# Expert-phase gate/up waits on the tensor engine, and a re-ordered pipeline tail that splits the last expert's hidden and down products into halves

A Trainium2 kernel in raw Bass, reviewed for correctness before it was run.

## The reference

~~~python
import numpy as np
import jax
import jax.numpy as jnp
def _softmax(x, axis=-1):
    return jax.nn.softmax(x, axis=axis)
def _gelu(x):
    return jax.nn.gelu(x, approximate=True)
def _silu(x):
    return jax.nn.silu(x)
def _sigmoid(x):
    return jax.nn.sigmoid(x)
def _layernorm(x, axis=-1, eps=1e-05):
    m = jnp.mean(x, axis=axis, keepdims=True)
    v = jnp.var(x, axis=axis, keepdims=True)
    return (x - m) / jnp.sqrt(v + eps)
def _scatter_add(tgt, idx, src, axis=0):
    return tgt.at[idx].add(src)
def _segment_sum(src, seg, n):
    return jax.ops.segment_sum(src, seg, n)
kernel_name = 'mk_prb_d1_jaxref_r2_dfc1ee'
def setup_inputs(seed: int=0):
    np.random.seed(seed)
    _w = jnp.asarray
    def _L0_attn_setup():
        import jax, jax.numpy as jnp
        import numpy as np
        import math
        NUM_RFS = 512
        DIM = 512
        OUT_DIM = 512
        B, S = (4, 1024)
        def _rfs(xw, ab, AB, gs):
            dot_products = jnp.einsum('...d,rd->...r', xw, ab[:, None] * gs)
            correction = (0.5 * jnp.sum(xw * xw, axis=-1))[..., None] * (ab * ab)
            return 1.0 / math.sqrt(NUM_RFS) * AB * jnp.exp(dot_products - correction)
        key = jax.random.key(seed)
        k1, k2, k3, k4 = jax.random.split(key, 4)
        x = jax.random.normal(k1, (B, S, DIM), dtype=jnp.float32) * 0.03
        input_weights = jax.random.normal(k2, (OUT_DIM, DIM), dtype=jnp.float32) * 0.03
        xis = jax.random.uniform(k3, (NUM_RFS,), dtype=jnp.float32) * 0.5
        proj_matrix = jax.random.normal(k4, (NUM_RFS, DIM), dtype=jnp.float32)
        return {'x': x, 'input_weights': input_weights, 'xis': xis, 'proj_matrix': proj_matrix}
    _L0_attn_in = _L0_attn_setup()
    def _L0_ffn_setup():
        import jax, jax.numpy as jnp
        import numpy as np
        B, S, H = (2, 256, 512)
        E, I = (64, 256)
        K = 8
        G, TG = (8, 4)
        SCALE = 2.5
        T = B * S
        CAP = 256
        def _moe_forward(x, router_w, gate_w, up_w, down_w, shared_gate_w, shared_up_w, shared_down_w):
            b, s, h = x.shape
            tokens = x.reshape(-1, h)
            t = tokens.shape[0]
            logits = tokens @ router_w
            scores = jax.nn.sigmoid(logits)
            eg = E // G
            group_scores = scores.reshape(t, G, eg).max(axis=-1)
            _, sel_groups = jax.lax.top_k(group_scores, TG)
            group_mask = jnp.zeros((t, G), bool).at[jnp.arange(t)[:, None], sel_groups].set(True)
            expert_mask = jnp.repeat(group_mask, eg, axis=1)
            masked_scores = jnp.where(expert_mask, scores, 0.0)
            topk_w, topk_idx = jax.lax.top_k(masked_scores, K)
            topk_w = topk_w / jnp.clip(topk_w.sum(-1, keepdims=True), 1e-09)
            topk_w = topk_w * SCALE
            flat_e = topk_idx.reshape(-1)
            onehot = jax.nn.one_hot(flat_e, E, dtype=jnp.int32)
            prior = jnp.cumsum(onehot, axis=0) - onehot
            pos = jnp.take_along_axis(prior, flat_e[:, None], axis=1)[:, 0]
            valid = (pos < CAP).astype(tokens.dtype)
            pos_c = jnp.minimum(pos, CAP - 1)
            tidx = jnp.repeat(jnp.arange(t), K)
            dispatch = jnp.zeros((E, CAP, h), tokens.dtype)
            dispatch = dispatch.at[flat_e, pos_c].add(tokens[tidx] * valid[:, None])
            g = jnp.einsum('ech,ehi->eci', dispatch, gate_w)
            u = jnp.einsum('ech,ehi->eci', dispatch, up_w)
            expert_out = jnp.einsum('eci,eih->ech', jax.nn.silu(g) * u, down_w)
            gathered = expert_out[flat_e, pos_c]
            contrib = gathered * (topk_w.reshape(-1) * valid)[:, None]
            output = jnp.zeros((t, h), tokens.dtype).at[tidx].add(contrib)
            sg = jax.nn.silu(tokens @ shared_gate_w) * (tokens @ shared_up_w)
            output = output + sg @ shared_down_w
            return output.reshape(b, s, h)
        key = jax.random.key(seed)
        ks = jax.random.split(key, 9)
        s_h = 1.0 / np.sqrt(H)
        s_i = 1.0 / np.sqrt(I)
        return {'x': jax.random.normal(ks[0], (B, S, H), jnp.float32), 'router_w': jax.random.normal(ks[1], (H, E), jnp.float32) * s_h, 'gate_w': jax.random.normal(ks[2], (E, H, I), jnp.float32) * s_h, 'up_w': jax.random.normal(ks[3], (E, H, I), jnp.float32) * s_h, 'down_w': jax.random.normal(ks[4], (E, I, H), jnp.float32) * s_i, 'shared_gate_w': jax.random.normal(ks[5], (H, I), jnp.float32) * s_h, 'shared_up_w': jax.random.normal(ks[6], (H, I), jnp.float32) * s_h, 'shared_down_w': jax.random.normal(ks[7], (I, H), jnp.float32) * s_i}
    _L0_ffn_in = _L0_ffn_setup()
    _d = {'L0_attn_x': _L0_attn_in['x'], 'L0_attn_input_weights': _L0_attn_in['input_weights'], 'L0_attn_xis': _L0_attn_in['xis'], 'L0_attn_proj_matrix': _L0_attn_in['proj_matrix'], 'L0_ffn_router_w': _L0_ffn_in['router_w'], 'L0_ffn_gate_w': _L0_ffn_in['gate_w'], 'L0_ffn_up_w': _L0_ffn_in['up_w'], 'L0_ffn_down_w': _L0_ffn_in['down_w'], 'L0_ffn_shared_gate_w': _L0_ffn_in['shared_gate_w'], 'L0_ffn_shared_up_w': _L0_ffn_in['shared_up_w'], 'L0_ffn_shared_down_w': _L0_ffn_in['shared_down_w']}
    _x0 = _d['L0_attn_x']
    _d['L0_attn_x'] = jax.random.normal(jax.random.fold_in(jax.random.key(seed), 1), (4, 2048, 512), dtype=_x0.dtype)
    del _x0
    return _d
def reference(L0_attn_x, L0_attn_input_weights, L0_attn_xis, L0_attn_proj_matrix, L0_ffn_router_w, L0_ffn_gate_w, L0_ffn_up_w, L0_ffn_down_w, L0_ffn_shared_gate_w, L0_ffn_shared_up_w, L0_ffn_shared_down_w):
    def _L0_attn_ref(x, input_weights, xis, proj_matrix):
        import jax, jax.numpy as jnp
        import numpy as np
        import math
        NUM_RFS = 512
        DIM = 512
        OUT_DIM = 512
        B, S = (4, 1024)
        def _rfs(xw, ab, AB, gs):
            dot_products = jnp.einsum('...d,rd->...r', xw, ab[:, None] * gs)
            correction = (0.5 * jnp.sum(xw * xw, axis=-1))[..., None] * (ab * ab)
            return 1.0 / math.sqrt(NUM_RFS) * AB * jnp.exp(dot_products - correction)
        ab = xis
        AB = jnp.exp(xis)
        weights = _rfs(input_weights, ab, AB, proj_matrix)
        feats = _rfs(x, ab, AB, proj_matrix)
        return jnp.einsum('bsr,or->bso', feats, weights)
    def _L0_ffn_ref(x, router_w, gate_w, up_w, down_w, shared_gate_w, shared_up_w, shared_down_w):
        import jax, jax.numpy as jnp
        import numpy as np
        B, S, H = (2, 256, 512)
        E, I = (64, 256)
        K = 8
        G, TG = (8, 4)
        SCALE = 2.5
        T = B * S
        CAP = 256
        def _moe_forward(x, router_w, gate_w, up_w, down_w, shared_gate_w, shared_up_w, shared_down_w):
            b, s, h = x.shape
            tokens = x.reshape(-1, h)
            t = tokens.shape[0]
            logits = tokens @ router_w
            scores = jax.nn.sigmoid(logits)
            eg = E // G
            group_scores = scores.reshape(t, G, eg).max(axis=-1)
            _, sel_groups = jax.lax.top_k(group_scores, TG)
            group_mask = jnp.zeros((t, G), bool).at[jnp.arange(t)[:, None], sel_groups].set(True)
            expert_mask = jnp.repeat(group_mask, eg, axis=1)
            masked_scores = jnp.where(expert_mask, scores, 0.0)
            topk_w, topk_idx = jax.lax.top_k(masked_scores, K)
            topk_w = topk_w / jnp.clip(topk_w.sum(-1, keepdims=True), 1e-09)
            topk_w = topk_w * SCALE
            flat_e = topk_idx.reshape(-1)
            onehot = jax.nn.one_hot(flat_e, E, dtype=jnp.int32)
            prior = jnp.cumsum(onehot, axis=0) - onehot
            pos = jnp.take_along_axis(prior, flat_e[:, None], axis=1)[:, 0]
            valid = (pos < CAP).astype(tokens.dtype)
            pos_c = jnp.minimum(pos, CAP - 1)
            tidx = jnp.repeat(jnp.arange(t), K)
            dispatch = jnp.zeros((E, CAP, h), tokens.dtype)
            dispatch = dispatch.at[flat_e, pos_c].add(tokens[tidx] * valid[:, None])
            g = jnp.einsum('ech,ehi->eci', dispatch, gate_w)
            u = jnp.einsum('ech,ehi->eci', dispatch, up_w)
            expert_out = jnp.einsum('eci,eih->ech', jax.nn.silu(g) * u, down_w)
            gathered = expert_out[flat_e, pos_c]
            contrib = gathered * (topk_w.reshape(-1) * valid)[:, None]
            output = jnp.zeros((t, h), tokens.dtype).at[tidx].add(contrib)
            sg = jax.nn.silu(tokens @ shared_gate_w) * (tokens @ shared_up_w)
            output = output + sg @ shared_down_w
            return output.reshape(b, s, h)
        return _moe_forward(x, router_w, gate_w, up_w, down_w, shared_gate_w, shared_up_w, shared_down_w)
    x = L0_attn_x
    xn = _layernorm(x, axis=-1)
    x = x + _L0_attn_ref(xn, L0_attn_input_weights, L0_attn_xis, L0_attn_proj_matrix) + _L0_ffn_ref(xn, L0_ffn_router_w, L0_ffn_gate_w, L0_ffn_up_w, L0_ffn_down_w, L0_ffn_shared_gate_w, L0_ffn_shared_up_w, L0_ffn_shared_down_w)
    return x
_drawn_inputs = setup_inputs
def setup_inputs(seed=0):
    import zlib
    import numpy as np
    out = dict(_drawn_inputs(seed))
    spreads = {}
    factors = {'L0_ffn_router_w': 2.97,
     'L0_ffn_gate_w': 2.981,
     'L0_ffn_up_w': 2.79,
     'L0_ffn_down_w': 2.794}
    for name, (base, spread) in spreads.items():
        noise = np.random.default_rng([zlib.crc32(name.encode()), seed]).standard_normal(out[name].shape)
        drawn = base * np.exp(spread * noise) if base else spread * noise
        out[name] = jnp.asarray(drawn.astype(out[name].dtype))
    for name, factor in factors.items():
        out[name] = (out[name] * factor).astype(out[name].dtype)
    return out
~~~

## The kernel before

This version passed the check below.

Parts that the change does not touch are left out, as marked.

~~~python
from contextlib import ExitStack
import concourse.bass as bass
from concourse import mybir
ALU = mybir.AluOpType
ACT = mybir.ActivationFunctionType
F32 = mybir.dt.float32
F32R = mybir.dt.float32r
BF16 = mybir.dt.bfloat16
I32 = mybir.dt.int32
U32 = mybir.dt.uint32
AX_X = mybir.AxisListType.X
P = 128
H = 512
HB = H // P
TOKENS = 8192
GROUP = 512
J = GROUP // P
GROUPS = TOKENS // GROUP
E = 64
EG = 8
RG = E // EG
TOP_GROUPS = 4
K = 8
CAP = 256
CB = CAP // P
I = 256
IB = I // P
SCALE = 2.5
EPS = 1e-5
RSQRT_SEED = 0x5F3759DF
SLOTS = E * CAP
SPARE = CAP
SQ = 32
STD = 3
XN_STD = 32 * STD
XN_QUAD = 16 * (HB + P // SQ)
ROW = H + E
GU = 2 * HB * I
DN = IB * H
BLOCKS = TOKENS // P
CHUNK = 4
CHUNKS = E // CHUNK
E_COLS = slice(48, 48 + CAP)
WARM = 26
# ... lines 45 to 55 left out
def four(i, k):
    return Turn(i + k // 2, k % 2, 1 - k // 2)
def at_least(eng, sem, value):
    if not (isinstance(value, int) and value <= 0):
        eng.wait_ge(sem, value)
def build(nc, x, iw, xis, proj, router_w, gate_w, up_w, down_w, sgate_w, sup_w, sdown_w, out):
    with ExitStack() as ctx:
        def sb(name, shape, dt=F32):
            return ctx.enter_context(nc.sbuf_tensor(name, shape, dt))
        def ps(name, shape):
            return ctx.enter_context(nc.psum_tensor(name, shape, F32))
        def sem(name):
            return ctx.enter_context(nc.semaphore(name))
        rows = nc.dram_tensor("rows", [TOKENS + SPARE, ROW], F32).ap()
        counts_d = nc.dram_tensor("counts_d", [E, 1 + BLOCKS, P], BF16).ap()
# ... lines 71 to 142 left out
        jump = sb("jump", [1 + BLOCKS, CHUNK, P], BF16)
        past = sb("past", [1 + BLOCKS, CHUNK, CAP], BF16)
        sign_sum = sb("sign_sum", [P, CHUNK, CB])
        slot_token = sb("slot_token", [P, CHUNK, CB])
        slot_spare = sb("slot_spare", [P, CHUNK, CB])
        raw = [sb(f"raw{b}", [P, GU + DN]) for b in range(2)]
        slot_cols = sb("slot_cols", [P, E * CB], U32)
        slot_w = [sb(f"slot_w{q}", [P, CB]) for q in range(4)]
        router_raw = gate_a[:, 0:HB * E].rearrange("p (c e) -> p c e", c=HB)
        xn_quarters = xn[:].rearrange("p j h -> p (j h)").rearrange("p (b j c) -> p b j c", b=HB, j=J)
        quad = raw[1][:, 0:J * H]
        quad_blocks = quad.rearrange("p (k i c) -> p c k i", i=SQ, c=HB)
        xt_whole = raw[0][:, 0:HB * GROUP].rearrange("p (c t) -> p c t", c=HB)
        square = hid
        iw_raw = raw[1][:, 0:HB * (H + 1)].rearrange("p (c d) -> p c d", c=HB)
        shared_raw = raw[0][:, 0:GU].rearrange("p (m h i) -> p m h i", m=2, h=HB)
        shared_first = outs[1][:, 0, :].rearrange("p (m i) -> p m i", m=2)
        router_first = outs[1][:, 1, 0:E]
        zeros = outs[0][:].rearrange("p a h -> p (a h)")[:, 0:ROW]
        xe = [xbuf[b][:].rearrange("p j h -> p (j h)")[:, 0:CB * ROW].rearrange("p (c h) -> p c h", c=CB)
              for b in range(2)]
        egu_hi = [proj_hi[:].rearrange("p a b -> p (a b)"), sgu_hi[:, :]]
        egu_lo = [proj_lo[:].rearrange("p a b -> p (a b)"), sgu_lo[:, :]]
        egu_raw = [raw[b][:, 0:GU].rearrange("p (a q i) -> p a i q", q=P, i=IB) for b in range(2)]
        edn_hi = [sdn_hi[:, :], feat_hi[:, 0:IB, :].rearrange("p a b -> p (a b)")]
        edn_lo = [sdn_lo[:, :], feat_lo[:, 0:IB, :].rearrange("p a b -> p (a b)")]
        ptr = ps("ptr", [P, 2, 512])
        pmm2 = ps("pmm", [P, 2, 512])
        pout2 = ps("pout", [P, 2, 512])
        pmm = [pmm2[:, b, :] for b in range(2)]
        pout = [pout2[:, b, :] for b in range(2)]
        plp = ps("plp", [P, 2, 512])
        plog = plp[:, 0, :]
        ppos = plp[:, 1, :]
        plook = [t.rearrange("p (e c t) -> p e c t", e=2, c=CB) for t in (plog, ppos)]
        pdot = [pmm[0], pmm[1], pout[0], pout[1]]
        ptr_e = ptr[:].rearrange("p a b -> p (a b)").rearrange("p (h c) -> p h c", h=HB)
        ident_made = sem("ident_made")
        consts_made = sem("consts_made")
        ab_made = sem("ab_made")
        pads_made = sem("pads_made")
        proj_copied = sem("proj_copied")
        iw_norm_made = sem("iw_norm_made")
        iw_sums_made = sem("iw_sums_made")
        iw_sums_turned = sem("iw_sums_turned")
        pool_step = sem("pool_step")
        xis_loaded = sem("xis_loaded")
        proj_loaded = [sem(f"proj_loaded{half}") for half in range(2)]
        iw_loaded = [sem(f"iw_loaded{half}") for half in range(2)]
        router_loaded = sem("router_loaded")
        table_made = sem("table_made")
        xis_turned = sem("xis_turned")
        less_made = sem("less_made")
        less_turned = sem("less_turned")
        less_row_made = sem("less_row_made")
        iw_row_made = sem("iw_row_made")
        ab2_exp = sem("ab2_exp")
        ab2_made = sem("ab2_made")
        shared_loaded = sem("shared_loaded")
        router_less_made = sem("router_less_made")
        shared_less_made = sem("shared_less_made")
# ... lines 204 to 284 left out
        def _(sp):
# ... lines 286 to 294 left out
            def load_gate_up(b, gate, up):
                load_half(b, 0, gate)
                load_half(b, 1, up)
            def load_rows(place, source, loaded):
                sp.dma_start(place, source.rearrange("(p c) n -> p c n", p=P)).then_inc(loaded, 16)
            def load_down(b, down):
                sp.dma_start(raw[b][:, GU:], down.rearrange("(p c) h -> p (c h)", p=P)).then_inc(dn_loaded[b], 16)
# ... lines 302 to 393 left out
            for source, place, loaded in ((proj, xbuf[1], proj_loaded), (iw, iw_raw, iw_loaded)):
                for half in range(2):
                    at = slice(1 if half == 0 and source is iw else half * H // 2, (half + 1) * H // 2)
                    sp.dma_start(place[:, :, at], source.rearrange("(c p) d -> p c d", p=P)[:, :, at]).then_inc(
                        loaded[half], 16)
            sp.dma_start(iw_raw[:, :, H:], iw.rearrange("(c p) d -> p c d", p=P)[:, :, 0:1],
# ... lines 400 to 441 left out
            def refill(e):
# ... lines 443 to 447 left out
                sp.wait_ge(edn_hi_made, e.n - 1)
                sp.wait_ge(edn_lo_made, e.n - 1)
                load_down(b, down_w[e.n])
            sp.wait_ge(edn_lo_made, 1)
            load_down(0, down_w[2])
            refill(turn(3))
# ... lines 454 to 461 left out
        def _(act):
            copy = ACT.Copy
            def features(s, r, hi, scale=None, psum=pmm):
                act.wait_ge(dot_done, HB * s + r + 1)
                at_least(act, feat_lo_made, HB * s + r - 1)
                act.activation(feat[:, r % 2], psum[r % len(psum)], ACT.Exp, scale=ab[:, r:r + 1]).then_inc(exp_done, 1)
                act.wait_ge(exp_done, HB * s + r + 1)
                if scale is None:
                    act.activation(hi[:, r, :], feat[:, r % 2], copy).then_inc(feat_hi_made, 1)
                else:
                    act.activation(hi[:, r, :], feat[:, r % 2], copy, scale=scale).then_inc(feat_hi_made, 1)
            def hidden(g, i):
                act.wait_ge(gate_done, IB * g.n + i + 1)
                at_least(act, hid_made, IB * g.n + i)
                act.activation(gate_t[:], pmm[0], ACT.Tanh, scale=0.5).then_inc(tanh_done, 1)
            def hidden_hi(g, i):
                act.wait_ge(hid_made, IB * g.n + i + 1)
                act.activation(shid_hi[:, i, :], hid[:], copy).then_inc(hid_hi_made, 1)
            def copy_logits(g):
                act.wait_ge(logits_t_done, g.n + 1)
                at_least(act, chosen_made, g.n)
                act.activation(logits_t, plog, copy).then_inc(logits_t_made, 1)
            def exp_logits(g):
                act.wait_ge(logits_summed, g.n + 1)
                act.activation(expn[:], expn[:], ACT.Exp, scale=-1.0).then_inc(expn_made, 1)
            def hi_half(n, half, dst, psum=ptr):
                act.wait_ge(turned, 2 * n + half + 1)
                act.activation(dst[:, 2 * half:2 * half + 2, :], psum[:], copy).then_inc(xt_hi_made, 1)
            def hi_quad(g, half):
                act.wait_ge(quad_turned, 2 * (g.n - STD) + half + 1)
                act.wait_ge(up_done, IB * (g.n - 1))
                at = slice(2 * half, 2 * half + 2)
                act.activation(xt_hi[g.b][:, at, :], xt_whole[:, at, :], copy).then_inc(xt_hi_made, 1)
            def sum_signs(n):
                for q in range(2):
# ... lines 497 to 503 left out
            def shared_hi(m):
                at = slice(m * GU // 2, (m + 1) * GU // 2)
                act.wait_ge(shared_less_made, m + 1)
                act.activation(sgu_hi[:, at], raw[0][:, at], copy).then_inc(shared_hi_made, 1)
            def first_group(g):
                nxt = g.next()
# ... lines 510 to 513 left out
                act.wait_ge(dn_loaded[0], 16)
                act.activation(sdn_hi[:], raw[0][:, GU:], copy).then_inc(shared_hi_made, 1)
                hidden(g, 0)
                hi_half(nxt.n + 2, 0, xt_hi[nxt.b])
# ... lines 518 to 523 left out
            def second_group(g):
# ... lines 525 to 534 left out
                exp_logits(nxt)
            def gate_up_hi(e, parts=(0, 1)):
                for m in parts:
                    at = slice(m * HB, (m + 1) * HB)
                    act.wait_ge(gu_loaded[e.b][m], 16 * (e.i + 1))
                    act.activation(egu_hi[e.b].rearrange("p (a i q) -> p a i q", i=IB, q=P)[:, at],
                                   egu_raw[e.b][:, at], copy).then_inc(egu_hi_made[m], 1)
            def group(g, last=False):
                nxt = g.next()
                for r in range(HB):
# ... lines 545 to 560 left out
                if last:
                    act.wait_ge(up_done, IB * GROUPS)
                    gate_up_hi(turn(1))
                    sum_signs(1)
# ... lines 565 to 588 left out
            act.wait_ge(less_turned, 1)
            act.activation(less_row[:], ppos[0:6, :], copy).then_inc(less_row_made, 1)
            act.wait_ge(router_less_made, 1)
            act.activation(router[:, :, 0:E], router_raw, copy).then_inc(router_hi_made, 1)
            act.wait_ge(iw_sums_turned, 1)
            act.activation(iw_row[:], ppos[0:6, :], copy).then_inc(iw_row_made, 1)
            for half in range(2):
                hi_half(2, half, xt_hi[0], (ptr, plp)[half])
            shared_hi(0)
            act.wait_ge(ab2_made, 1)
# ... lines 599 to 601 left out
            copy_logits(turn(0))
            features(0, 2, wt_hi, scale=ab2[:, 2:3], psum=pdot)
            features(0, 3, wt_hi, scale=ab2[:, 3:4], psum=pdot)
            first_group(turn(0))
            second_group(turn(1))
            with act.Fori(1, GROUPS // 2 - 1) as i:
                for b in range(2):
                    group(Turn(i, b))
            group(turn(GROUPS - 2))
            group(turn(GROUPS - 1), last=True)
            def down_hi(e):
                act.wait_ge(dn_loaded[e.b], 16 * (e.i + (2 if e.b == 0 else 1)))
                act.activation(edn_hi[e.b], raw[e.b][:, GU:], copy).then_inc(edn_hi_made, 1)
            def e_turned_hi(e):
                act.wait_ge(e_turned, e.n + 1)
                act.activation(xt_hi[e.b][:, :, E_COLS], ptr_e, copy).then_inc(e_xt_hi_made, 1)
            def e_silu(e):
                act.wait_ge(e_gate_done, e.n + 1)
                at_least(act, e_hid_made, e.n)
                act.activation(gate_t[:], pmm[0], ACT.Silu).then_inc(silu_done, 1)
            def e_hidden_hi(e):
                act.wait_ge(e_hid_made, e.n + 1)
                act.activation(hid_hi[:, e.b].rearrange("p a b -> p (a b)"), hid[:], copy).then_inc(
                    e_hid_hi_made, 1)
            def e_out(e):
                act.wait_ge(slot_w_made, e.n + 1)
                at_least(act, added, 16 * CB * (e.n - 1))
                for c in range(CB):
                    act.wait_ge(down_done, CB * e.n + c + 1)
                    act.activation(outs[e.b][:, c], pout[c], copy, scale=slot_w[e.q][:, c:c + 1]).then_inc(
                        e_out_made, 1)
            def stage(e, next_rows=True, next_weights=True, out_prev=True, look=None):
                if next_rows:
                    e_turned_hi(e.next())
                if next_weights:
                    gate_up_hi(e.next())
                e_silu(e)
                down_hi(e)
                e_hidden_hi(e)
                if out_prev:
                    e_out(e.prev())
                if look is not None:
                    sum_signs(look)
            e_turned_hi(turn(0))
            stage(turn(0), next_weights=False, out_prev=False)
            for b in range(2):
                act.wait_ge(out_stored[b], 16 * GROUPS)
            stage(turn(1))
            with act.Fori(0, CHUNKS - 2) as m:
                for k in range(CHUNK):
                    stage(four(2 * m + 1, k), look=m + 2 if k == 1 else None)
            for n in range(E - 6, E - 1):
                stage(turn(n))
            stage(turn(E - 1), next_rows=False, next_weights=False)
            e_out(turn(E - 1))
        @block.vector
        def _(dve):
            steps = [0]
            def step(ins, base=0, apart=False):
                ins.then_inc(vec_step, 1)
                steps[0] += 1
                dve.wait_ge(vec_step, base + steps[0])
                if apart:
                    dve.memset(wait_carrier[:], 0.0)
            def split(values, rounded, three, lo, made):
                step(dve.tensor_copy(rounded[:], values[:]))
                at = three[:].rearrange("p c t k -> p t c k")
                for k in range(3):
                    if k != lo:
                        dve.tensor_copy(at[:, :, :, k], rounded[:].bitcast(F32))
                dve.tensor_tensor(at[:, :, :, lo], values[:], rounded[:].bitcast(F32), ALU.subtract).then_inc(made, 1)
            def less_first(dst, source, first):
                return dve.tensor_tensor(dst, source, first, ALU.subtract)
            def lo_half(n, half, hi, lo, psum=ptr):
                dve.wait_ge(xt_hi_made, 2 * n + half + 1)
                at = slice(2 * half, 2 * half + 2)
                dve.tensor_tensor(lo[:, at, :], psum[:], hi[:, at, :].bitcast(F32), ALU.subtract).then_inc(
                    xt_lo_made, 1)
            def turn_quad(g, half):
                dve.wait_ge(quad_loaded, 16 * HB * (g.n - STD + 1))
                at_least(dve, xt_hi_made, 2 * (g.n - 1 + 2) + 2)
                at = slice(2 * half, 2 * half + 2)
                dve.transpose(xt_whole[:, at, :].rearrange("p c (k i) -> p c k i", i=SQ),
                              quad_blocks[:, at]).then_inc(quad_turned, 1)
            def lo_quad(g, half):
                dve.wait_ge(xt_hi_made, 2 * (g.n + 2) + half + 1)
                at = slice(2 * half, 2 * half + 2)
                dve.tensor_tensor(xt_lo[g.b][:, at, :], xt_whole[:, at, :], xt_hi[g.b][:, at, :].bitcast(F32),
                                  ALU.subtract).then_inc(xt_lo_made, 1)
            def features_lo(s, r, hi, lo, scale=1.0):
                dve.wait_ge(feat_hi_made, HB * s + r + 1)
                if isinstance(scale, float):
                    ins = dve.tensor_tensor(lo[:, r, :], feat[:, r % 2], hi[:, r, :].bitcast(F32), ALU.subtract)
                else:
# ... lines 696 to 724 left out
            def normalise(g, base):
# ... lines 726 to 742 left out
                dve.wait_ge(xn_made, g.n + 1)
                dve.tensor_copy(xn_first[:], first).then_inc(first_kept, 1)
                dve.wait_ge(first_kept, g.n + 1)
                dve.scalar_tensor_tensor(out=first, in0=mean_var[:, :, 1], scalar=float(H), in1=rstd2[:],
                                         op0=ALU.mult, op1=ALU.mult).then_inc(norm_made, 1)
            def sum_logits(g):
                dve.wait_ge(logits_done, g.n + 1)
# ... lines 750 to 779 left out
            def weigh(g, base):
# ... lines 781 to 786 left out
                dve.scalar_tensor_tensor(out=weight[:], in0=weight[:], scalar=SCALE,
                                         in1=wsum[:].unsqueeze(2).to_broadcast([P, J, E]),
                                         op0=ALU.mult, op1=ALU.mult).then_inc(w_made, 1)
            def count(g):
                at_least(dve, counts_stored[g.b], 32 * g.i)
# ... lines 792 to 802 left out
            def slot_tokens(n):
# ... lines 804 to 810 left out
                dve.scalar_tensor_tensor(out=slot_spare[:], in0=slot_token[:], scalar=float(TOKENS),
                                         in1=slot_id[:], op0=ALU.is_ge, op1=ALU.mult).then_inc(spare_made, 1)
                dve.wait_ge(spare_made, n + 1)
                dve.tensor_tensor(slot_cols[:, bass.ds(CHUNK * CB * n, CHUNK * CB)],
                                  slot_token[:].rearrange("p e c -> p (e c)"),
                                  slot_spare[:].rearrange("p e c -> p (e c)"), ALU.add).then_inc(slot_cols_made, 1)
            def hidden(g, i, base):
                dve.wait_ge(tanh_done, IB * g.n + i + 1)
                step(dve.scalar_tensor_tensor(out=gate_a[:], in0=gate_t[:], scalar=1.0, in1=pmm[0],
                                              op0=ALU.add, op1=ALU.mult), base)
                dve.wait_ge(up_done, IB * g.n + i + 1)
                at_least(dve, hid_hi_made, IB * g.n + i)
                dve.scalar_tensor_tensor(out=hid[:], in0=gate_a[:], scalar=0.5, in1=pmm[1],
                                         op0=ALU.mult, op1=ALU.mult).then_inc(hid_made, 1)
            def hidden_lo(g, i):
                dve.wait_ge(hid_hi_made, IB * g.n + i + 1)
                dve.tensor_tensor(shid_lo[:, i, :], hid[:], shid_hi[:, i, :].bitcast(F32),
                                  ALU.subtract).then_inc(hid_lo_made, 1)
            def output(g, j):
                dve.wait_ge(out_done, J * g.n + j + 1)
                dve.wait_ge(residual_loaded[j // 2], 16 * (g.n + 1))
                tile = outs[j // 2][:, j % 2, :]
                dve.tensor_tensor(tile, pout[j % 2], tile, ALU.add).then_inc(out_free, 1)
            def shared_lo(m):
                at = slice(m * GU // 2, (m + 1) * GU // 2)
                dve.wait_ge(shared_hi_made, m + 1)
                dve.tensor_tensor(sgu_lo[:, at], raw[0][:, at], sgu_hi[:, at].bitcast(F32), ALU.subtract).then_inc(
                    shared_lo_made, 1)
            def shared_down_lo():
                dve.wait_ge(shared_hi_made, 3)
                dve.tensor_tensor(sdn_lo[:], raw[0][:, GU:], sdn_hi[:].bitcast(F32), ALU.subtract).then_inc(
                    shared_lo_made, 1)
            def first_group(g, base):
# ... lines 844 to 877 left out
            def second_group(g, base):
# ... lines 879 to 893 left out
                route(g, base)
            def group(g, base, last=False):
                nxt, later = g.next(), Turn(g.i + 1, g.b)
                features_lo(1 + g.n, 0, feat_hi, feat_lo)
# ... lines 898 to 947 left out
            def gate_up_lo(e, parts=(0, 1)):
                for m in parts:
                    at = slice(m * HB, (m + 1) * HB)
                    dve.wait_ge(egu_hi_made[m], e.n + 1)
                    dve.tensor_tensor(egu_lo[e.b].rearrange("p (a i q) -> p a i q", i=IB, q=P)[:, at],
                                      egu_raw[e.b][:, at],
                                      egu_hi[e.b].bitcast(F32).rearrange("p (a i q) -> p a i q", i=IB, q=P)[:, at],
                                      ALU.subtract).then_inc(egu_lo_made[m], 1)
            dve.memset(wait_carrier[:], 0.0).then_inc(out_free, 2)
            dve.memset(iw_raw[:, :, 0], 0.0).then_inc(pads_made, 1)
# ... lines 958 to 962 left out
            dve.wait_ge(ab2_exp, 1)
            dve.tensor_scalar(ab2[:], ab2[:], 1.0 / H, None, ALU.mult).then_inc(ab2_made, 1)
            dve.wait_ge(proj_loaded[0], 16)
            dve.tensor_copy(less[:, 1], xbuf[1][:, :, 0])
# ... lines 967 to 986 left out
            dve.tensor_tensor(router[:, :, E:], router_raw, router[:, :, 0:E].bitcast(F32),
                              ALU.subtract).then_inc(router_made, 1)
            dve.wait_ge(shared_loaded, 64)
            def less_shared(m):
# ... lines 991 to 1016 left out
            start += per_group * (GROUPS - 2)
            group(turn(GROUPS - 2), start, last=True)
            start += steps[0]
            steps[0] = 0
            last_group(turn(GROUPS - 1), start)
            def down_lo(e):
                dve.wait_ge(edn_hi_made, e.n + 1)
                dve.tensor_tensor(edn_lo[e.b], raw[e.b][:, GU:], edn_hi[e.b].bitcast(F32),
                                  ALU.subtract).then_inc(edn_lo_made, 1)
            def slot_weights(e):
                at_least(dve, e_out_made, CB * (e.n - 3))
                dve.tensor_copy(slot_w[e.q][:].unsqueeze(2), xe[e.b][:, :, bass.ds(H + e.n, 1)]).then_inc(
                    slot_w_made, 1)
            def e_turned_lo(e):
                dve.wait_ge(e_xt_hi_made, e.n + 1)
                slot_weights(e)
                dve.tensor_tensor(xt_lo[e.b][:, :, E_COLS], ptr_e, xt_hi[e.b][:, :, E_COLS].bitcast(F32),
                                  ALU.subtract).then_inc(e_xt_lo_made, 1)
            def e_hidden(e):
                dve.wait_ge(silu_done, e.n + 1)
                dve.wait_ge(e_up_done, e.n + 1)
                at_least(dve, e_hid_hi_made, e.n)
                at_least(dve, e_hid_lo_made, e.n)
                dve.tensor_tensor(hid[:], gate_t[:], pmm[1], ALU.mult).then_inc(e_hid_made, 1)
            def e_hidden_lo(e):
                dve.wait_ge(e_hid_hi_made, e.n + 1)
                dve.tensor_tensor(hid_lo[:, e.b].rearrange("p a b -> p (a b)"), hid[:],
                                  hid_hi[:, e.b].rearrange("p a b -> p (a b)").bitcast(F32),
                                  ALU.subtract).then_inc(e_hid_lo_made, 1)
            def stage(e, next_rows=True, next_weights=True, look=None):
                if next_rows:
                    e_turned_lo(e.next())
                if next_weights:
                    gate_up_lo(e.next())
                e_hidden(e)
                down_lo(e)
                e_hidden_lo(e)
                if look is not None:
                    look[0](look[1])
            e_turned_lo(turn(0))
            output(turn(GROUPS - 1), 3)
            stage(turn(0), next_weights=False)
            stage(turn(1))
            with dve.Fori(0, CHUNKS - 2) as m:
                for k in range(CHUNK):
                    stage(four(2 * m + 1, k), look=(pass_blocks, None, slot_tokens, None)[k] and (
                        (pass_blocks, None, slot_tokens, None)[k], m + 2))
            for n in range(E - 6, E - 1):
                stage(turn(n))
            stage(turn(E - 1), next_rows=False, next_weights=False)
        @block.tensor
        def _(pe):
            def products(psum, pairs, first=True, final=True):
                for n, (lh, ll, rh, rl) in enumerate(pairs):
                    pe.matmul(psum, lh, rh, start=first and n == 0, stop=False)
                    pe.matmul(psum, lh, rl, start=False, stop=False)
                    ins = pe.matmul(psum, ll, rh, start=False, stop=final and n == len(pairs) - 1)
                return ins
            def turn_half(n, src, half, psum=ptr, free=None):
                at_least(pe, xt_lo_made, 2 * n + half if free is None else free)
                for h in range(2):
                    for j in range(J):
                        block = src[:, j, 2 * half + h:H:HB]
                        ins = pe.transpose(psum[:, h, j * P:(j + 1) * P], block, ident[:])
                ins.then_inc(turned, 1)
            def turn_six(small):
                for c in range(HB):
                    ins = pe.transpose(ppos[0:6, c * P:(c + 1) * P], small[:, c].rearrange("p t k -> p (t k)"),
                                       ident[:])
                return ins
            def projected(r, hi, lo, blocks=range(HB), final=False, psum=pmm):
                at = slice(r * P, (r + 1) * P)
                return products(psum[r % len(psum)], [(proj_hi[:, d, at], proj_lo[:, d, at], hi[:, d, :], lo[:, d, :])
                                             for d in blocks], first=0 in blocks, final=final)
            def iw_correction(r):
                pe.matmul(pdot[r], less_row[:, r * P:(r + 1) * P], iw_row[:], start=False,
                          stop=True).then_inc(dot_done, 1)
            def dense_dots(g, blocks=range(HB)):
                pe.wait_ge(xt_lo_made, 2 * (g.n + 2) + 2)
                for r in blocks:
                    if r < 2:
                        at_least(pe, hid_made, IB * g.n)
                    if isinstance(g.n, int) and g.n == 0 and r < 2:
                        pe.wait_ge(exp_done, r + 1)
                    else:
                        pe.wait_ge(exp_done, HB * (g.n + 1) + r - 1)
                    projected(r, xt_hi[g.b], xt_lo[g.b], final=True).then_inc(dot_done, 1)
            def shared_products(g, i, m, blocks=range(HB)):
                if 0 not in blocks:
# ... lines 1106 to 1108 left out
                else:
                    pe.wait_ge(hid_made, IB * g.n + 1)
                final = HB - 1 in blocks
                at = [slice(m * HB * I + h * I + i * P, m * HB * I + h * I + (i + 1) * P) for h in range(HB)]
# ... lines 1113 to 1155 left out
            def shared_down(g, j):
                at = slice(j * P, (j + 1) * P)
                pe.wait_ge(hid_lo_made, IB * (g.n + 1))
                products(pout[j % 2], [(shid_hi[:, i, at], shid_lo[:, i, at], sdn_hi[:, i * H:(i + 1) * H],
                                           sdn_lo[:, i * H:(i + 1) * H]) for i in range(IB)],
                         first=False).then_inc(out_done, 1)
            def output(g, j):
                attention(g, j)
                shared_down(g, j)
            def first_group(g):
# ... lines 1166 to 1185 left out
                output(g, 3)
            def group(g, second=False):
                nxt = g.next()
                dense_dots(g)
# ... lines 1190 to 1255 left out
            for r in range(HB):
                iw_correction(r)
            pe.wait_ge(router_made, 1)
            logits(turn(0))
            dense_dots(turn(0), (0,))
            pe.wait_ge(consts_made, 1)
            fold_logits(turn(0))
            first_group(turn(0))
            group(turn(1), second=True)
            with pe.Fori(1, GROUPS // 2 - 1) as i:
                for b in range(2):
                    group(Turn(i, b))
            group(turn(GROUPS - 2))
            last_group(turn(GROUPS - 1))
            def e_turn(e):
                pe.wait_ge(gathered[e.b], 16 * CB * (e.i + 1))
                at_least(pe, e_xt_lo_made, e.n)
                for h in range(HB):
                    for c in range(CB):
                        ins = pe.transpose(ptr_e[:, h, c * P:(c + 1) * P], xe[e.b][:, c, h * P:(h + 1) * P],
                                           ident[:])
                ins.then_inc(e_turned, 1)
            def e_gate_up(e, parts=(0, 1)):
                pe.wait_ge(e_xt_lo_made, e.n + 1)
                at_least(pe, e_hid_made, e.n)
                for m in parts:
                    pe.wait_ge(egu_lo_made[m], e.n + 1)
                    for i in range(IB):
                        at = [slice(m * HB * I + h * I + i * P, m * HB * I + h * I + (i + 1) * P)
                              for h in range(HB)]
                        ins = products(pmm[m][:, i * CAP:(i + 1) * CAP], [
                            (egu_hi[e.b][:, at[h]], egu_lo[e.b][:, at[h]], xt_hi[e.b][:, h, E_COLS],
                             xt_lo[e.b][:, h, E_COLS]) for h in range(HB)])
                    ins.then_inc((e_gate_done, e_up_done)[m], 1)
            def e_down(e):
                pe.wait_ge(e_hid_lo_made, e.n + 1)
                pe.wait_ge(edn_lo_made, e.n + 1)
                for c in range(CB):
                    at_least(pe, e_out_made, CB * (e.n - 1) + c + 1)
                    at = slice(c * P, (c + 1) * P)
                    products(pout[c], [
                        (hid_hi[:, e.b, i, at], hid_lo[:, e.b, i, at], edn_hi[e.b][:, i * H:(i + 1) * H],
                         edn_lo[e.b][:, i * H:(i + 1) * H]) for i in range(IB)]).then_inc(down_done, 1)
            e_turn(turn(0))
            output(turn(GROUPS - 1), 3)
            e_gate_up(turn(0), (0,))
            e_turn(turn(1))
            e_gate_up(turn(0), (1,))
            pe.wait_ge(out_free, 2 + J * GROUPS)
            e_turn(turn(2))
            e_gate_up(turn(1))
            e_down(turn(0))
            with pe.Fori(0, CHUNKS - 2) as m:
                for k in range(CHUNK):
                    e = four(2 * m + 1, k)
                    e_turn(e.next())
                    e_gate_up(e)
                    if k == 1:
                        look_up(m + 2)
                    e_down(e.prev())
            for n in range(E - 6, E - 1):
                e_turn(turn(n + 1))
                e_gate_up(turn(n))
                e_down(turn(n - 1))
            e_gate_up(turn(E - 1))
            e_down(turn(E - 2))
            e_down(turn(E - 1))
        @block.gpsimd
        def _(pool):
            steps = [0]
            def step(ins):
                ins.then_inc(pool_step, 1)
                steps[0] += 1
            def wait_apart(sem, value, sink=pool_sink):
                pool.wait_ge(sem, value)
                pool.tensor_tensor(sink[:], pool_carrier[:], pool_carrier[:], ALU.add)
            step(pool.memset(ident[:], 0.0))
            pool.wait_ge(pool_step, steps[0])
            pool.affine_select(out=ident[:], in_=ident[:], compare_op=ALU.not_equal, fill=1.0, base=0,
                               pattern=[[-1, P]], channel_multiplier=1).then_inc(ident_made, 1)
            step(pool.memset(pool_carrier[:], 0.0))
            step(pool.memset(upto[:], 1.0))
            step(pool.memset(ones[:], 1.0))
            step(pool.memset(lower[:], 1.0))
            step(pool.memset(zeros, 0.0))
            step(pool.memset(no_count[:], 0.0))
            step(pool.memset(earlier[0][:, 0, :], 0.0))
            step(pool.memset(jump[:], float(P)))
            step(pool.iota(slot_row_i[:], [[1, CAP]], base=0, channel_multiplier=0))
            step(pool.iota(slot_id_i[:], [[0, CHUNK], [P, CB]], base=0, channel_multiplier=1))
            pool.wait_ge(pool_step, steps[0])
            step(pool.affine_select(out=upto[:], in_=upto[:], compare_op=ALU.is_ge, fill=0.0, base=0,
# ... lines 1348 to 1379 left out
            def add_rows(e):
                at_least(pool, added, 16 * CB * e.n)
                for c in range(CB):
                    at = CB * e.n + c
                    pool.wait_ge(e_out_made, at + 1)
                    pool.indirect_dma_start(
                        out=out, out_offset=bass.IndirectOffsetOnAxis(ap=slot_cols[:, at:at + 1], axis=0),
# ... lines 1387 to 1402 left out
            for n in range(E - 4, E):
                add_rows(turn(n))
            pool.wait_ge(added, 16 * CB * E)
_INS = ['L0_attn_x', 'L0_attn_input_weights', 'L0_attn_xis', 'L0_attn_proj_matrix', 'L0_ffn_router_w',
        'L0_ffn_gate_w', 'L0_ffn_up_w', 'L0_ffn_down_w', 'L0_ffn_shared_gate_w', 'L0_ffn_shared_up_w',
        'L0_ffn_shared_down_w']
def kernel(**inputs):
# ... lines 1410 to 1415 left out
    for name in _INS:
        a = _np.ascontiguousarray(inputs[name])
        arrays[f"in_{name}_dram"] = a
        args.append(nc.dram_tensor(f"in_{name}_dram", a.shape, _mybir.dt.from_np(a.dtype), kind="ExternalInput").ap())
    args.append(nc.dram_tensor("out_0_dram", (TOKENS + SPARE, H), _mybir.dt.from_np(_np.dtype("float32")),
# ... lines 1421 to 1425 left out
~~~

## The change

The change shortens stalls in the expert loop and in its drain. The gate product of an expert now waits only for the previous expert's Silu, which is the reader of its bank, while the up product keeps waiting for the previous hidden product. In the tail, the down products of experts 61 and 62 move between gate and up parts. The last expert works in two 256-column halves, with its second up half placed in the idle transpose bank, so that multiply, split and down product overlap.

~~~diff
--- before.py
+++ after.py
@@ -175,8 +175,9 @@
         plog = plp[:, 0, :]
         ppos = plp[:, 1, :]
         plook = [t.rearrange("p (e c t) -> p e c t", e=2, c=CB) for t in (plog, ppos)]
         pdot = [pmm[0], pmm[1], pout[0], pout[1]]
+        last_up = ptr[:, 0, 0:CAP]
         ptr_e = ptr[:].rearrange("p a b -> p (a b)").rearrange("p (h c) -> p h c", h=HB)
         ident_made = sem("ident_made")
         consts_made = sem("consts_made")
         ab_made = sem("ab_made")
@@ -622,8 +623,11 @@
             def e_hidden_hi(e):
                 act.wait_ge(e_hid_made, e.n + 1)
                 act.activation(hid_hi[:, e.b].rearrange("p a b -> p (a b)"), hid[:], copy).then_inc(
                     e_hid_hi_made, 1)
+            def e_last_hidden_hi(e, i):
+                act.wait_ge(e_hid_made, e.n + i + 1)
+                act.activation(hid_hi[:, e.b, i, :], hid[:, i * CAP:(i + 1) * CAP], copy).then_inc(e_hid_hi_made, 1)
             def e_out(e):
                 act.wait_ge(slot_w_made, e.n + 1)
                 at_least(act, added, 16 * CB * (e.n - 1))
                 for c in range(CB):
@@ -649,11 +653,21 @@
             stage(turn(1))
             with act.Fori(0, CHUNKS - 2) as m:
                 for k in range(CHUNK):
                     stage(four(2 * m + 1, k), look=m + 2 if k == 1 else None)
-            for n in range(E - 6, E - 1):
+            for n in range(E - 6, E - 2):
                 stage(turn(n))
-            stage(turn(E - 1), next_rows=False, next_weights=False)
+            e_turned_hi(turn(E - 1))
+            gate_up_hi(turn(E - 1))
+            e_silu(turn(E - 2))
+            down_hi(turn(E - 2))
+            e_out(turn(E - 3))
+            e_hidden_hi(turn(E - 2))
+            e_silu(turn(E - 1))
+            down_hi(turn(E - 1))
+            e_out(turn(E - 2))
+            for i in range(IB):
+                e_last_hidden_hi(turn(E - 1), i)
             e_out(turn(E - 1))
         @block.vector
         def _(dve):
             steps = [0]
@@ -1037,8 +1051,19 @@
                 dve.wait_ge(e_up_done, e.n + 1)
                 at_least(dve, e_hid_hi_made, e.n)
                 at_least(dve, e_hid_lo_made, e.n)
                 dve.tensor_tensor(hid[:], gate_t[:], pmm[1], ALU.mult).then_inc(e_hid_made, 1)
+            def e_last_hidden(e, i):
+                dve.wait_ge(silu_done, e.n + 1)
+                dve.wait_ge(e_up_done, e.n + i + 1)
+                dve.wait_ge(e_hid_hi_made, e.n)
+                dve.wait_ge(e_hid_lo_made, e.n)
+                at = slice(i * CAP, (i + 1) * CAP)
+                dve.tensor_tensor(hid[:, at], gate_t[:, at], (pmm[1][:, at], last_up)[i], ALU.mult).then_inc(e_hid_made, 1)
+            def e_last_hidden_lo(e, i):
+                dve.wait_ge(e_hid_hi_made, e.n + i + 1)
+                dve.tensor_tensor(hid_lo[:, e.b, i, :], hid[:, i * CAP:(i + 1) * CAP],
+                                  hid_hi[:, e.b, i, :].bitcast(F32), ALU.subtract).then_inc(e_hid_lo_made, 1)
             def e_hidden_lo(e):
                 dve.wait_ge(e_hid_hi_made, e.n + 1)
                 dve.tensor_tensor(hid_lo[:, e.b].rearrange("p a b -> p (a b)"), hid[:],
                                   hid_hi[:, e.b].rearrange("p a b -> p (a b)").bitcast(F32),
@@ -1062,9 +1087,12 @@
                     stage(four(2 * m + 1, k), look=(pass_blocks, None, slot_tokens, None)[k] and (
                         (pass_blocks, None, slot_tokens, None)[k], m + 2))
             for n in range(E - 6, E - 1):
                 stage(turn(n))
-            stage(turn(E - 1), next_rows=False, next_weights=False)
+            down_lo(turn(E - 1))
+            for i in range(IB):
+                e_last_hidden(turn(E - 1), i)
+                e_last_hidden_lo(turn(E - 1), i)
         @block.tensor
         def _(pe):
             def products(psum, pairs, first=True, final=True):
                 for n, (lh, ll, rh, rl) in enumerate(pairs):
@@ -1276,18 +1304,40 @@
                                            ident[:])
                 ins.then_inc(e_turned, 1)
             def e_gate_up(e, parts=(0, 1)):
                 pe.wait_ge(e_xt_lo_made, e.n + 1)
-                at_least(pe, e_hid_made, e.n)
                 for m in parts:
+                    if m == 0:
+                        at_least(pe, silu_done, e.n)
+                    else:
+                        at_least(pe, e_hid_made, e.n)
                     pe.wait_ge(egu_lo_made[m], e.n + 1)
                     for i in range(IB):
                         at = [slice(m * HB * I + h * I + i * P, m * HB * I + h * I + (i + 1) * P)
                               for h in range(HB)]
-                        ins = products(pmm[m][:, i * CAP:(i + 1) * CAP], [
+                        place = pmm[m][:, i * CAP:(i + 1) * CAP]
+                        if m == 1 and i == 1 and isinstance(e.n, int) and e.n == E - 1:
+                            place = last_up
+                        ins = products(place, [
                             (egu_hi[e.b][:, at[h]], egu_lo[e.b][:, at[h]], xt_hi[e.b][:, h, E_COLS],
                              xt_lo[e.b][:, h, E_COLS]) for h in range(HB)])
+                        if m == 1 and i == 0 and isinstance(e.n, int) and e.n == E - 1:
+                            ins.then_inc(e_up_done, 1)
                     ins.then_inc((e_gate_done, e_up_done)[m], 1)
+            def e_last_down(e):
+                pe.wait_ge(edn_lo_made, e.n + 1)
+                for i in range(IB):
+                    pe.wait_ge(e_hid_lo_made, e.n + i + 1)
+                    for c in range(CB):
+                        if i == 0:
+                            pe.wait_ge(e_out_made, CB * (e.n - 1) + c + 1)
+                        at = slice(c * P, (c + 1) * P)
+                        ins = products(pout[c], [(hid_hi[:, e.b, i, at], hid_lo[:, e.b, i, at],
+                                                  edn_hi[e.b][:, i * H:(i + 1) * H],
+                                                  edn_lo[e.b][:, i * H:(i + 1) * H])],
+                                       first=i == 0, final=i == IB - 1)
+                        if i == IB - 1:
+                            ins.then_inc(down_done, 1)
             def e_down(e):
                 pe.wait_ge(e_hid_lo_made, e.n + 1)
                 pe.wait_ge(edn_lo_made, e.n + 1)
                 for c in range(CB):
@@ -1312,15 +1362,20 @@
                     e_gate_up(e)
                     if k == 1:
                         look_up(m + 2)
                     e_down(e.prev())
-            for n in range(E - 6, E - 1):
+            for n in range(E - 6, E - 2):
                 e_turn(turn(n + 1))
                 e_gate_up(turn(n))
                 e_down(turn(n - 1))
-            e_gate_up(turn(E - 1))
+            e_turn(turn(E - 1))
+            e_gate_up(turn(E - 2), (0,))
+            e_down(turn(E - 3))
+            e_gate_up(turn(E - 2), (1,))
+            e_gate_up(turn(E - 1), (0,))
             e_down(turn(E - 2))
-            e_down(turn(E - 1))
+            e_gate_up(turn(E - 1), (1,))
+            e_last_down(turn(E - 1))
         @block.gpsimd
         def _(pool):
             steps = [0]
             def step(ins):
~~~

## The check

The check is the build for the chip, then a run in the instruction-level simulator with its race detector on. The run must end, and the outputs must be finite and agree with the reference within bounds. The ways it can end:

A. it passes
B. a data race: two accesses to the same memory (SBUF, PSUM or DRAM) that nothing orders, a PSUM bank conflict among them
C. a semaphore race: a wait that different increments can meet, or an increment or clear that is not ordered with a wait and can change what the wait sees
D. deadlock or hang: instructions wait on each other for ever, whether the build finds the cycle, the simulator stops, or the run times out
E. NaN or inf turns up in an output or on the way
F. wrong values: finite, but they differ from the reference by more than the check allows
G. a read of memory that was never written or still holds another tile's data, or an access out of bounds
H. the build refuses the kernel: no space, an operand or instruction that the hardware rules do not allow, or a check of the builder such as low-precision accumulation
I. the chip stops the program with an error

## The review, before the run

Experts are numbered 0 to 63, with CB = IB = 2.

**Weaker gate wait, every trip.** `pmm[0]` is read in this phase only by `e_silu`, so `at_least(pe, silu_done, e.n)` covers the write-after-read. `pmm[1]` is read by `e_hidden` and keeps `e_hid_made`. The two are separate 2 KiB banks, so gate(e) may overlap DVE reading `pmm[1]`. `gate_t` stays safe because `e_silu` itself waits `e_hid_made >= e.n`. Everything after the up part on PE still has the old ordering. At e = 0 both waits vanish, as before.

**Work lists.** PE runs turn 63, gate 62, down 61, up 62, gate 63, down 62, up 63, last down. ACT runs turned_hi and gate_up_hi 63, silu 62, down_hi 62, out 61, hidden_hi 62, silu 63, down_hi 63, out 62, two half copies, out 63. DVE runs stages through 62, then `down_lo(63)` and the two halves. Each expert's step appears exactly once.

**Counts.**
- `e_up_done` is 63 after expert 62, then 64 and 65. DVE waits `e.n + i + 1` = 64, 65.
- `e_hid_made`, `e_hid_hi_made` and `e_hid_lo_made` likewise reach 64 and 65, against waits of 64 and 65.
- `isinstance(e.n, int)` holds for `turn(E - 1)`, so the extra increment is emitted only there.
- `down_done` gets one increment per c, on i = 1, reaching 127 and 128. `e_out(63)` waits for exactly those.
- `e_last_down` waits `e_out_made` at 125 and 126, which are the two reads of `e_out(62)`.

**`last_up` in the transpose bank (least trusted).** `ptr[:, 0, 0:CAP]` overlays `ptr_e`. The last transposes there are `e_turn(63)`. ACT reads them, then DVE waits `e_xt_hi_made`, reads them and raises `e_xt_lo_made` to 64. `e_gate_up(63)` waits for 64 before any matmul. No later turn uses the bank. DVE reads `pmm[1][:, 0:256]` while PE fills `last_up`, in another bank. Both halves are fully written before they are read, and the stale upper half of `pmm[1]` is not read.

**Interleaved down groups.** `e_last_down` opens `pout[0]` and `pout[1]` together. They are different banks, so each start clears only its own bits. The i = 1 products carry start=False and accumulate. The order within each c matches `e_down`, so the numerics are unchanged.

**Reused SBUF.**
- `down_hi(63)` overwrites the operand of `e_down(61)`. It follows silu 63, hence gate 63, which PE issues after down 61. `down_hi(62)` follows gate 62, after down 60.
- `hid_hi`/`hid_lo` slot 1 was last read by down 61. The new writes follow `e_up_done >= 64`, later in PE order.
- `hid` is rewritten only once both `e_hid_hi_made` and `e_hid_lo_made` reach 63. The second half is disjoint from what ACT copies.
- `gate_up_hi(63)` and `e_turned_hi(63)` follow `e_turn(63)`, which PE issues after both parts of expert 61.
- `outs` and `slot_w` keep their existing guards.

**Deadlock.**
- Out 61 now precedes hidden_hi 62 on ACT. It needs down 61, which needs gate 62 and stage 61 results, all earlier on ACT and DVE.
- Up 62 needs only `e_hid_made` 62, so hidden 62 follows, then hidden_hi 62.
- Down 62 needs hidden_lo 62 and `e_out(61)`. Up 63 follows and releases the first half.
- `e_last_down` needs `e_out(62)`, which ACT issues before the half copies.
- DVE's early `down_lo(63)` needs only `down_hi(63)`, which ACT reaches without any expert-63 hidden work.
- SP's down load for 63 needs counts of 62. No cycle is found.

**Operands.** The multiply reads one SBUF and one PSUM tensor, both [128, 256]. `hid_hi[:, e.b, i, :]` matches the flattened layout used before. Matmul shapes equal those of `e_down`.

The remaining doubt is in omitted SP and Pool lines that might rely on the old gate timing. The visible ones of the expert phase wait on split, output or add counts.

A 93%, B 2%, C 1%, D 2%, E 0.3%, F 0.7%, G 0.5%, H 0.4%, I 0.1%.

Forecast: A

## The result

The version passed the check.

## An earlier try

An earlier version of this change failed with a data race:

~~~text
PsumBankConflict: PSUM bank conflict (core 0): DVE READ(pmm) and the earlier PE WRITE(pmm) both use PSUM bank 3, partitions 0-31, and nothing orders them: the earlier instruction is PE instruction #7579 and engine DVE is only synchronized with PE instructions through #7567. Two engines may not access one 2048-byte PSUM bank within the same 32-partition quadrant at the same time, reads included and whether or not their bytes overlap (here partitions 0-127 on PE and 0-127 on DVE): the bank is one single-ported RAM per partition and the hardware does not arbitrate. On trn2 the NEFF runs to completion and NRT reports TRAINIUM_NC_ERROR_TYPE_PSUM_COLLISION (NRT_EXEC_COMPLETED_WITH_ERR, code 1004), a colliding read can return corrupted data and a colliding Activation or DVE write is mostly dropped; measured for every pairing of a PE write, an Activation read or write and a DVE read or write in one block, clean across quadrants and across banks. Order the two with a semaphore wait, or put them on different banks. (neuron-cc's scheduler fences such pairs, in a pass concourse does not run; Tile serializes the accesses to each PSUM bank.)
[cut]
~~~

From that version to this one:

~~~diff
--- before.py
+++ after.py
@@ -170,18 +170,19 @@
         pmm2 = ps("pmm", [P, 2, 512])
         pout2 = ps("pout", [P, 2, 512])
         pmm = [pmm2[:, b, :] for b in range(2)]
         pout = [pout2[:, b, :] for b in range(2)]
         plp = ps("plp", [P, 2, 512])
         plog = plp[:, 0, :]
         ppos = plp[:, 1, :]
         plook = [t.rearrange("p (e c t) -> p e c t", e=2, c=CB) for t in (plog, ppos)]
         pdot = [pmm[0], pmm[1], pout[0], pout[1]]
+        last_up = ptr[:, 0, 0:CAP]
         ptr_e = ptr[:].rearrange("p a b -> p (a b)").rearrange("p (h c) -> p h c", h=HB)
         ident_made = sem("ident_made")
         consts_made = sem("consts_made")
         ab_made = sem("ab_made")
         pads_made = sem("pads_made")
         proj_copied = sem("proj_copied")
         iw_norm_made = sem("iw_norm_made")
         iw_sums_made = sem("iw_sums_made")
         iw_sums_turned = sem("iw_sums_turned")
@@ -1051,19 +1052,19 @@
                 at_least(dve, e_hid_hi_made, e.n)
                 at_least(dve, e_hid_lo_made, e.n)
                 dve.tensor_tensor(hid[:], gate_t[:], pmm[1], ALU.mult).then_inc(e_hid_made, 1)
             def e_last_hidden(e, i):
                 dve.wait_ge(silu_done, e.n + 1)
                 dve.wait_ge(e_up_done, e.n + i + 1)
                 dve.wait_ge(e_hid_hi_made, e.n)
                 dve.wait_ge(e_hid_lo_made, e.n)
                 at = slice(i * CAP, (i + 1) * CAP)
-                dve.tensor_tensor(hid[:, at], gate_t[:, at], pmm[1][:, at], ALU.mult).then_inc(e_hid_made, 1)
+                dve.tensor_tensor(hid[:, at], gate_t[:, at], (pmm[1][:, at], last_up)[i], ALU.mult).then_inc(e_hid_made, 1)
             def e_last_hidden_lo(e, i):
                 dve.wait_ge(e_hid_hi_made, e.n + i + 1)
                 dve.tensor_tensor(hid_lo[:, e.b, i, :], hid[:, i * CAP:(i + 1) * CAP],
                                   hid_hi[:, e.b, i, :].bitcast(F32), ALU.subtract).then_inc(e_hid_lo_made, 1)
             def e_hidden_lo(e):
                 dve.wait_ge(e_hid_hi_made, e.n + 1)
                 dve.tensor_tensor(hid_lo[:, e.b].rearrange("p a b -> p (a b)"), hid[:],
                                   hid_hi[:, e.b].rearrange("p a b -> p (a b)").bitcast(F32),
                                   ALU.subtract).then_inc(e_hid_lo_made, 1)
@@ -1307,19 +1308,22 @@
                 for m in parts:
                     if m == 0:
                         at_least(pe, silu_done, e.n)
                     else:
                         at_least(pe, e_hid_made, e.n)
                     pe.wait_ge(egu_lo_made[m], e.n + 1)
                     for i in range(IB):
                         at = [slice(m * HB * I + h * I + i * P, m * HB * I + h * I + (i + 1) * P)
                               for h in range(HB)]
-                        ins = products(pmm[m][:, i * CAP:(i + 1) * CAP], [
+                        place = pmm[m][:, i * CAP:(i + 1) * CAP]
+                        if m == 1 and i == 1 and isinstance(e.n, int) and e.n == E - 1:
+                            place = last_up
+                        ins = products(place, [
                             (egu_hi[e.b][:, at[h]], egu_lo[e.b][:, at[h]], xt_hi[e.b][:, h, E_COLS],
                              xt_lo[e.b][:, h, E_COLS]) for h in range(HB)])
                         if m == 1 and i == 0 and isinstance(e.n, int) and e.n == E - 1:
                             ins.then_inc(e_up_done, 1)
                     ins.then_inc((e_gate_done, e_up_done)[m], 1)
             def e_last_down(e):
                 pe.wait_ge(edn_lo_made, e.n + 1)
                 for i in range(IB):
                     pe.wait_ge(e_hid_lo_made, e.n + i + 1)
~~~

## Which parts matter

Each of these was run through the same check:

- the change without its part at lines 626 to 655 (from `def e_out(e):`) of the kernel before: deadlocked ("DeadlockException: Deadlock detected! / simulate(): machine quiescent with 20 timeline(s) still parked — deadlock: /   core 0 I-1390: parked on SemWait { wait: SyncWait { sync_type: semaphore, id: 203, ant_name: Some("down_done"), wait_mode: sem_ge_imm, wait_value: Some(127), wait_reg: None }, receive_overhead_ns: 8 }")

## Why

**The last expert's up product.** This is the place the earlier try decides. That try kept both halves of expert 63's up product in `pmm[1]`. DVE's multiply of the first half waited for `e_up_done` at 64, which the first half raises, while PE went on into the second half. The tool reported `DVE READ(pmm) and the earlier PE WRITE(pmm) both use PSUM bank 3`, PE instruction #7579 against synchronisation through #7567. The gap of 12 fits one half, four `h` pairs of three matmuls. Columns 0 to 255 and 256 to 511 are disjoint, but one fp32 [128, 512] slice fills one 2 KiB bank.

The passing version sends the second half to `last_up = ptr[:, 0, 0:CAP]`, and DVE reads `(pmm[1][:, at], last_up)[i]`. The first read and PE's concurrent writes are now in different banks.

**Old contents of the `ptr` bank.** The last expert transposes there are `e_turn(turn(E - 1))`. ACT copies them, then DVE reads them and raises `e_xt_lo_made` to 64. `e_gate_up(63)` opens with `pe.wait_ge(e_xt_lo_made, e.n + 1)`, so both readers are done before `last_up` is written. No later turn uses the bank. Reusing a bank with a pending reader would have brought the conflict back (not run).

**Gate wait.** `at_least(pe, silu_done, e.n)` covers `pmm[0]`, which `e_silu` alone reads in this phase. The up part keeps `at_least(pe, e_hid_made, e.n)`, because `e_hidden` reads `pmm[1]`. Giving both parts the Silu wait would, in the expert loop, leave PE's up write unordered with that read (not run). `gate_t` is still protected by the wait on `e_hid_made` inside `e_silu`.

**Counts of the halves.** The increments of the two halves must agree on every engine. `e_up_done`, `e_hid_made`, `e_hid_hi_made` and `e_hid_lo_made` stand at 63 after expert 62 and reach 64 and 65. The run without the ACT part shows the dependence. ACT then makes one whole copy, `e_hidden_hi(63)`, which brings `e_hid_hi_made` to 64 and no further.

In that run, in code order:
- ACT's last item is `e_out(63)`, after that single copy. It waits for `down_done` at 2·63 + 1 = 127.
- PE's last item is `e_last_down(63)`, whose i = 1 products would give 127.
- DVE's last item is `e_last_hidden_lo(63, 1)`, which waits for `e_hid_hi_made` at 65.

ACT waits for PE, PE waits for `e_hid_lo_made` at 65 from DVE, and DVE waits for a second copy that ACT's list does not hold. The message prints the wait at 127. The other two waits are counted from the code.

**Order in the tail.** DVE runs `down_lo(turn(E - 1))` before the half multiplies. ACT reaches `down_hi(turn(E - 1))` before the half copies, so this closes. With `down_hi(63)` behind the half copies, ACT and DVE would wait for each other (not run).

**Down accumulation.** `e_last_down` keeps the groups for c = 0 and c = 1 open together, with `first=i == 0`. `pout[0]` and `pout[1]` are separate banks. In one bank, the second group's start would clear the first group's written bits, as the Trainium skill's PSUM page describes, and the first group's next product would overwrite its partial sum (not run). `wait_ge(e_out_made, CB * (e.n - 1) + c + 1)` asks for 125 and 126, so `e_out(62)` has read each bank before the first new product into it.

**Not settled.** No run isolates the weaker gate wait, the move of `e_down(61)` and `e_down(62)`, or the split of the last down product. No time is shown, so whether the change gains speed is open. The marked-out SP and Pool lines are covered only by the passing run.

## On a chip

No run on a chip is shown, so the accuracy of the Silu table and of the split matmuls there, and the time gained, stay open. The PSUM conflict that the earlier try met is, by the Trainium skill's PSUM page, a hardware error that can also return wrong data. The pass with the race detector on shows no such pair left in the simulated order, which is evidence from the simulator only.

## The review in hindsight

The forecast of a pass was right, and the place given the least trust, `last_up` in the transpose bank, is what replaced the place where the earlier try had failed, the upper half of `pmm[1]`. The deciding step was "DVE reads `pmm[1][:, 0:256]` while PE fills `last_up`, in another bank." It judged the overlap by bank and not by columns, which is the distinction the conflict message turns on. The review also closed the new bank's own history through `e_xt_lo_made` at 64.

The count list was the second sound step. It carried all four half counters to 64 and 65 and matched `down_done` at 127 and 128. The run without the ACT part stops at exactly that 127.

One sentence is looser than the code. "Up 62 needs only `e_hid_made` 62" leaves out the waits on `e_xt_lo_made` and `egu_lo_made[1]` at 63, and that up 62 stands behind down 61 in PE's list. Both counts are raised by DVE in stage 61, so the conclusion is unaffected.

## What to carry to other kernels

When a producer's PSUM result is split so that a reader can start on the first part, put the parts in different banks. Disjoint columns of one bank still conflict within the same 32-partition quadrant when two engines access them and nothing orders the two, as the earlier try shows. When one step becomes two, recount every semaphore along the chain on all engines, because one engine left with a single increment can park the rest, as the run without the ACT part shows. When a bank is borrowed, find its last reader on each engine and the wait that puts that reader before the first new write.
